# A change to a kernel

A Trainium2 kernel in raw Bass. Each change is traced through the code before it is run; then its result is given, and at the end why.

## The inputs

From the reference program:

~~~python
kernel_name = 'mk_adaln_d2_jaxref_r8_c41b63'
~~~

The reference program's inputs, by name, type and shape:

~~~text
L0_attn_x: float32 [8, 512, 128]
L0_attn_Wq: float32 [128, 128]
L0_attn_bq: float32 [128]
L0_attn_Aq: float32 [8, 128]
L0_attn_Bq: float32 [128, 8]
L0_attn_Wk: float32 [128, 128]
L0_attn_bk: float32 [128]
L0_attn_Ak: float32 [8, 128]
L0_attn_Bk: float32 [128, 8]
L0_attn_Wv: float32 [128, 128]
L0_attn_bv: float32 [128]
L0_attn_Av: float32 [8, 128]
L0_attn_Bv: float32 [128, 8]
L0_attn_Wo: float32 [128, 128]
L0_attn_bo: float32 [128]
L0_attn_Ao: float32 [8, 128]
L0_attn_Bo: float32 [128, 8]
L0_ffn_w_router: float32 [8, 128]
L0_ffn_W1: float32 [8, 512, 128]
L0_ffn_b1: float32 [8, 512]
L0_ffn_W2: float32 [8, 128, 512]
L0_ffn_b2: float32 [8, 128]
L0_ffn_Ws1: float32 [512, 128]
L0_ffn_bs1: float32 [512]
L0_ffn_Ws2: float32 [128, 512]
L0_ffn_bs2: float32 [128]
L0_c: float32 [8, 128]
L0_wmod: float32 [128, 768]
L1_attn_conv_w: float32 [128, 1, 4]
L1_attn_conv_b: float32 [128]
L1_attn_Win: float32 [128, 80]
L1_attn_b_in: float32 [80]
L1_attn_Wout: float32 [16, 128]
L1_attn_b_out: float32 [128]
L1_attn_A_log: float32 [16]
L1_ffn_dw_kernel: float32 [128, 1, 3]
L1_ffn_dw_bias: float32 [128]
L1_ffn_pw_w: float32 [128, 128]
L1_ffn_pw_b: float32 [128]
L1_ffn_router_w: float32 [8, 128]
L1_ffn_router_b: float32 [8]
L1_ffn_expert_w: float32 [8, 128, 128]
L1_ffn_expert_b: float32 [8, 128]
L1_ffn_out_w: float32 [128, 128]
L1_ffn_out_b: float32 [128]
L1_ffn_norm_w: float32 [128]
L1_ffn_ff_down_w: float32 [32, 128]
L1_ffn_ff_down_b: float32 [32]
L1_ffn_ff_up_w: float32 [128, 32]
L1_ffn_ff_up_b: float32 [128]
L1_c: float32 [8, 128]
L1_wmod: float32 [128, 768]
~~~

## The kernel

This version passes the check below. Parts that the changes do not touch are left out, as marked.

~~~python
from contextlib import ExitStack
import numpy as np
import concourse.bass as bass
from concourse import mybir
P = 128
NB = 8
NT = 32
F32 = mybir.dt.float32
F32R = mybir.dt.float32r
BF16 = mybir.dt.bfloat16
I32 = mybir.dt.int32
U32 = mybir.dt.uint32
# ... lines 13 to 90 left out
def adaln_kernel(nc, x_d, p0_d, p1_d, p2_d, p3_d, w12_d, small_d, ones_d, rows_d, out_d):
    ctx = ExitStack()
    with ctx:
# ... lines 94 to 97 left out
        X = sb("X", [P, NT, P])
# ... lines 99 to 104 left out
        stats = sb("stats", [P, NT, 6])
        lnw = sb("lnw", [P, 6, NT])
# ... lines 107 to 119 left out
        HT = sb("HT", [P, NT, ROW], F32, R)
# ... lines 121 to 124 left out
        lg = sb("lg", [P, NT, 8], F32, R)
# ... lines 126 to 130 left out
        posf = sb("posf", [P, 2, NT], F32, R)
        pos = sb("pos", [P, 2, NT], U32, R)
# ... lines 133 to 341 left out
        def dve_gates(e, k, g):
# ... lines 343 to 348 left out
            e.tensor_tensor(HT[:, a:c, 131], w[:, 4, :, 4], w[:, 4, :, 5], ALU.subtract).then_inc(*k.inc("gates", g))
# ... lines 350 to 389 left out
        def scatter(e, k, first, last):
            for i in range(first, last):
                g = next(g for g, (a, c) in GROUP0.items() if a <= i < c)
                k.wait_ge("pos", g)
                k.wait_ge("gates", g)
# ... lines 395 to 399 left out
        def attention():
# ... lines 401 to 806 left out
            def pe(e, k):
# ... lines 808 to 814 left out
                def bank_d(key):
                    if len(ring_d) >= 2:
                        k.wait_ge(*ring_d[-2])
                    elif ring_d:
# ... lines 819 to 973 left out
        def ffn0():
# ... lines 975 to 1005 left out
            def sp(e, k):
# ... lines 1007 to 1025 left out
                k.wait_ge("scatter", NT - 1)
# ... lines 1027 to 1034 left out
            def pool(e, k):
# ... lines 1036 to 1050 left out
                scatter(e, k, 20, NT)
# ... lines 1052 to 1065 left out
            def act(e, k):
                def gelu(n, fc):
                    u, w = 4 * n + fc, biases(n)
                    k.wait_ge("up_mm", u)
                    if u >= 3:
                        k.wait_ge("gl_p" if low_on_pool(u - 3) else "gl", u - 3)
                    e.activation(Gf[:, u % 3], PS[:, u % 3, :], ACT.Gelu_apprx_tanh,
                                 bias=w[:, fc:fc + 1]).then_inc(*k.inc("gelu", u))
                    if fc % 2:
                        k.wait_ge("gelu", u)
                        if u >= 8:
                            k.wait_ge("down_mm", u - 8)
                        e.activation(Gh[:, u % 8], Gf[:, u % 3], ACT.Copy).then_inc(*k.inc("gh_a", u))
# ... lines 1079 to 1097 left out
                def logits():
                    k.wait_ge("rt_mm", NB - 1)
                    e.activation(lg[:, NT - 4:NT, :].rearrange("p t e -> p (t e)"), PS[:, where("lgt", NB - 1), 0:32],
                                 ACT.Copy).then_inc(*k.inc("lgt", NB - 1))
                xh(0)
                for n in range(NTILE + 2):
                    for fc in range(4):
                        if fc == 0 and n >= 2:
                            out(n - 2)
                        if n < NTILE:
                            gelu(n, fc)
# ... lines 1109 to 1122 left out
            def dve(e, k):
# ... lines 1124 to 1175 left out
                def halves(n, fc):
# ... lines 1177 to 1179 left out
                    if fc % 2 == 0:
                        k.wait_ge("gelu", u)
                        e.tensor_copy(Gh[:, u % 8], Gf[:, u % 3]).then_inc(*k.inc("gh", u))
                        k.wait_own("gh")
                    elif not low_on_pool(u):
# ... lines 1185 to 1246 left out
            def pe(e, k):
# ... lines 1248 to 1258 left out
                def features():
                    k.wait_ge("htok", NB - 1)
                    bk = misc("hTf", NB - 1, "hTf", NB - 1)
                    for t in range(4):
                        m = e.transpose(PS[:, bk, t * P:(t + 1) * P], HT[:, NT - 4 + t, 0:P], ident)
# ... lines 1264 to 1277 left out
                def up(n, fc):
# ... lines 1279 to 1282 left out
                    if u >= 3:
                        k.wait_ge("gelu", u - 3)
# ... lines 1285 to 1315 left out
                k.wait_ge("gelu", 4 * NTILE - 1)
# ... lines 1317 to 1335 left out
        LNG = {0: (0, 4), 1: (4, 12), 2: (12, NT)}
# ... lines 1337 to 1361 left out
        def ssm():
# ... lines 1363 to 1493 left out
            def dve(e, k):
# ... lines 1495 to 1508 left out
                def combine(b):
                    k.wait_ge("ygs", b)
                    e.tensor_tensor(xtiles(b), xtiles(b), yg[:, b, :, 0], ALU.add).then_inc(*k.inc("x_b", b))
                    k.wait_own("x_b")
                    dve_ln_var(e, k, "s", b, X, 1e-5, True)
# ... lines 1514 to 1531 left out
                for b in range(NB + 3):
                    if b < NB:
                        combine(b)
# ... lines 1535 to 1566 left out
                e.scalar_tensor_tensor(T(10), PS[:, 2, :], cv[:, 1:2], T(9), ALU.add, ALU.mult).then_inc(*k.inc("scan"))
                k.wait_ge("ch")
                e.tensor_tensor(XCl[:, 0], T(10), XCh[:, 0].bitcast(F32), ALU.subtract).then_inc(*k.inc("clow"))
                for j, (hf, t) in enumerate(YJ):
                    xv = X[:, 16 * hf + t:16 * hf + 16:4, :]
                    k.wait_ge("y_mm", j)
                    e.tensor_tensor(xv, xv, PS[:, YB[j % 5], :].rearrange("p (b n) -> p b n", b=4), ALU.add).then_inc(
                        *k.inc("ys", j))
                    if j == 3:
                        k.wait_own("ys")
                        dve_bn_group(e, k, 0)
            def pe(e, k):
                def zt(b):
                    k.wait_ge("z_a", "s", b)
                    k.wait_ge("z_p", "s", b)
                    if b >= 3:
                        k.wait_ge("hT", "s", b - 3)
                    for t in range(4):
                        m = e.transpose(PS[:, 5 + b % 3, t * P:(t + 1) * P], Zs[:, b % 4, t, :], ident)
                    m.then_inc(*k.inc("zt_mm", "s", b))
                def proj(b):
                    c = slice(112 - 16 * b, 240 - 16 * b)
                    k.wait_ge("xl", "s", b)
                    for i in range(3):
                        m = product(e, PS[:, i, :], (WPh[:, i, c], WPl[:, i, c]), (XCh[:, b % 3], XCl[:, b % 3]),
                                    b == 0, b == NB - 1)
                    m.then_inc(*k.inc("proj_mm", b))
                pe_rows(e, mf[:, 1, 2], 3).then_inc(*k.inc("row_mm", 1, 2))
                k.wait_ge("ga1")
                pe_rows(e, mf[:, 1, 5], 3).then_inc(*k.inc("row_mm", 1, 5))
                zt(0)
                zt(1)
                for b in range(NB):
                    if b + 2 < NB:
                        zt(b + 2)
                    proj(b)
                    if b == 2:
                        k.wait_ge("p3")
                        k.wait_ge("gb1")
                        e.matmul(PS[:, 3, 0:1], W["pwT"], W["dwb"], start=True, stop=True).then_inc(*k.inc("pwb_mm"))
                k.wait_ge("hT", "s", NB - 1)
                k.wait_ge("ones")
                k.wait_ge("bg1l")
                k.wait_ge("wog1l")
                k.wait_ge("pwb")
                for j, (hf, t) in enumerate(YJ):
                    o, c = PS[:, YB[j % 5], :], slice(4 * hf, 4 * hf + 4)
                    if j >= 5:
                        k.wait_ge("ys", j - 5)
                    e.matmul(o, ones[:], BGp[:, c, :], start=True, stop=False)
                    if j == 0:
                        k.wait_ge("ch")
                    e.matmul(o, XCh[:, 0, t * P:(t + 1) * P], WOGh[:, c, :], start=False, stop=False)
                    e.matmul(o, XCh[:, 0, t * P:(t + 1) * P], WOGl[:, c, :], start=False, stop=False)
                    if j == 0:
                        k.wait_ge("clow")
                    e.matmul(o, XCl[:, 0, t * P:(t + 1) * P], WOGh[:, c, :], start=False, stop=True).then_inc(*k.inc("y_mm", j))
            return pe, dve, act, pool, sp
        parts_c = ssm()
        def ffn1():
            D = ExitStack()
            Z = sb("Zd", [P, 2, 4, P], F32, D)
            Hd = sb("Hd", [P, 3, 514], F32, D)
            Hdh = sb("Hdh", [P, 2, 514], F32R, D)
            Hdl = sb("Hdl", [P, 2, 514], F32R, D)
            X1 = sb("X1", [P, NB, 512], F32, D)
            X1h = sb("X1h", [P, NB, 512], F32R, D)
            X1l = sb("X1l", [P, NB, 512], F32R, D)
            FUG = sb("FUG", [P, 8, P], F32, D)
            DG = stage[:].rearrange("p a n -> p (a n)")[:, 0:1024].rearrange("p (b n) -> p b n", b=8)
            sx = sb("sx", [P, 2, 512], F32, D)
            lg = sb("lg1", [P, NT, 8], F32, D)
            wk = sb("wk1", [P, 5, NT, 8], F32, D)
            gt = sb("gt1", [P, NT, 8], F32, D)
            ye = sb("ye", [P, 4, 8, P], F32, D)
            cb = sb("cb", [P, 2, 4, P], F32, D)
            cT = sb("cT", [P, 2, 512], F32, D)
            hs = sb("hs", [P, 2, 4, P], F32, D)
            hT = sb("hT1", [P, 2, 512], F32, D)
            ff = sb("ff", [P, 2, 512], F32, D)
# ... lines 1647 to 1653 stand in the diff
            bank = {}
            where = lambda *key: bank.get(key, 4)
            def sp(e, k):
                for b in range(NB):
                    k.wait_ge("x_o", b)
                    e.dma_start(out_d[:, 4 * b:4 * b + 4, :], xtiles(b)).then_inc(*k.dma("out"))
                k.wait_own("out")
            def pool(e, k):
                def rms(b):
                    a = 4 * b
                    me, mo, ve, vo = (stats[:, a:a + 4, i] for i in (1, 4, 2, 5))
                    m, d, v, _, rs, _ = (lnw[:, i, a:a + 4] for i in range(6))
                    k.wait_ge("bn", "r", b)
                    e.tensor_tensor(m, me, me, ALU.mult)
                    e.tensor_tensor(d, mo, mo, ALU.mult)
                    e.tensor_tensor(v, ve, vo, ALU.add).then_inc(*k.inc("p"))
                    k.wait_own("p")
                    e.tensor_tensor(d, m, d, ALU.add)
                    e.tensor_scalar(v, v, 1.0 / 128, 1e-6, ALU.mult, ALU.add).then_inc(*k.inc("p"))
                    k.wait_own("p")
                    e.tensor_scalar(d, d, 0.5, None, ALU.mult).then_inc(*k.inc("p"))
                    k.wait_own("p")
                    e.tensor_tensor(v, v, d, ALU.add).then_inc(*k.inc("p"))
                    k.wait_own("p")
                    e.tensor_tensor(rs, v, half[:, 0:4], ALU.pow).then_inc(*k.inc("ln_rs", "r", b))
                def z(b):
                    k.wait_ge("ln_nm", "g", lng(b))
                    if b >= 2:
                        k.wait_ge("zt_mm", "d", b - 2)
                    for t in (2, 3):
                        m = normal(e, Z[:, b % 2, t, :], 4 * b + t)
                    m.then_inc(*k.inc("z_p", "d", b))
                def x1(b):
                    k.wait_ge("sx", b)
                    e.tensor_tensor(X1[:, b], sx[:, b % 2], Hd[:, b % 3, 2:514], ALU.add).then_inc(*k.inc("x1s", b))
                def shift(b):
                    k.wait_ge("z_a", "d", b)
                    e.tensor_tensor(xtiles(b), xtiles(b), GF[:, b:b + 1, :].to_broadcast([P, 4, P]), ALU.add).then_inc(
                        *k.inc("xg", b))
                def last_weights(i):
                    if i == 0:
                        e.tensor_tensor(FUG[:], GB1[:], W["fuT"].unsqueeze(1).to_broadcast([P, 8, P]), ALU.mult).then_inc(
                            *k.inc("fu"))
                    elif i == 1:
                        k.wait_own("fu")
                        e.tensor_scalar(FUG[:], FUG[:], 0.25, None, ALU.mult).then_inc(*k.inc("fug"))
                    else:
                        k.wait_ge("gbn")
                        for b in range(4 * (i - 2), 4 * (i - 1)):
                            m = e.tensor_scalar(DG[:, b], ident, cl[:, b:b + 1], None, ALU.mult)
                        m.then_inc(*k.inc("dg", i))
                e.memset(Hd[:, :, 0:2], 0.0).then_inc(*k.inc("const", "hd0"))
                z(0)
                pool_ln_group(e, k, 1)
# ... lines 1708 to 1714 stand in the diff
                        e.tensor_tensor(GF, GB1[:], W["fubB"].unsqueeze(1).to_broadcast([P, 8, P]), ALU.mult).then_inc(
                            *k.inc("gf"))
                    if p in front:
                        x1(front[p])
                    if p == 1:
                        k.wait_own("gf")
                    if 2 <= p < 6:
                        last_weights(p - 2)
                    if p % 2 == 0 and 0 <= p // 2 - 2 < NB:
                        rms(p // 2 - 2)
                    if p % 2 and p // 2 < NB:
                        shift(p // 2)
            def act(e, k):
                def z(b):
                    k.wait_ge("ln_nm", "g", lng(b))
                    if b >= 2:
                        k.wait_ge("zt_mm", "d", b - 2)
                    for t in (0, 1):
                        m = normal_act(e, Z[:, b % 2, t, :], 4 * b + t)
                    m.then_inc(*k.inc("z_a", "d", b))
                def hidden(b):
                    k.wait_ge("zt_mm", "d", b)
                    k.wait_ge("const", "hd0")
                    if b >= 3:
                        k.wait_ge("x1s", b - 3)
                    e.activation(Hd[:, b % 3, 2:514], PS[:, where("zd", b), :], ACT.Identity, bias=mf[:, 1, 3, b:b + 1],
                                 scale=mf[:, 1, 4, b:b + 1]).then_inc(*k.inc("hT", "d", b))
                    k.wait_ge("hT", "d", b)
                    if b >= 2:
                        k.wait_ge("pw_mm", b - 2)
                    e.activation(Hdh[:, b % 2], Hd[:, b % 3], ACT.Copy).then_inc(*k.inc("hh", "d", b))
                def silu(b):
                    k.wait_ge("pw_mm", b)
                    k.wait_ge("pwb")
                    if b >= 2:
                        k.wait_ge("x1s", b - 2)
                    e.activation(sx[:, b % 2], PS[:, where("pw", b), :], ACT.Silu, bias=cl[:, 8:9]).then_inc(*k.inc("sx", b))
                def x1h(b):
                    k.wait_ge("x1s", b)
                    e.activation(X1h[:, b], X1[:, b], ACT.Copy).then_inc(*k.inc("x1h", b))
                def tanh(g):
                    a, c = GROUP[g]
                    d = wk[:, 4, a:c, 5]
                    k.wait_ge("tdiff", g)
                    e.activation(d, d, ACT.Tanh, scale=0.5).then_inc(*k.inc("tanh", g))
                def expert(u):
                    k.wait_ge("y1_mm", u)
                    if u >= 4:
                        k.wait_ge("comb", u // 2 - 2)
                    o = 2 * (u % 2)
                    e.activation(ye[:, u % 4].rearrange("p e n -> p (e n)"), flat(PS[:, o:o + 2, :]),
                                 ACT.Silu).then_inc(*k.inc("ye", u))
                def turned(b):
                    k.wait_ge("ct_mm", b)
                    if b >= 2:
                        k.wait_ge("out_mm", b - 2)
                    e.activation(cT[:, b % 2], PS[:, where("ct", b), :], ACT.Copy).then_inc(*k.inc("cT", b))
                def norm(b):
                    k.wait_ge("ln_rs", "r", b)
                    if b >= 2:
                        k.wait_ge("hr_mm", b - 2)
                    for t in range(4):
                        m = e.activation(hs[:, b % 2, t], tiles(where("out", b))[:, t], ACT.Copy,
                                         scale=lnw[:, 4, 4 * b + t:4 * b + t + 1])
                    m.then_inc(*k.inc("hs", b))
                def hr(b):
                    k.wait_ge("hr_mm", b)
                    if b >= 2:
                        k.wait_ge("fo_mm", b - 2)
                    e.activation(hT[:, b % 2], PS[:, where("hr", b), :], ACT.Copy).then_inc(*k.inc("hrT", b))
                def gelu(b):
                    k.wait_ge("fd_mm", b)
                    if b >= 2:
                        k.wait_ge("fo_mm", b - 2)
                    e.activation(ff[:, b % 2], PS[:, where("fd", b), :], ACT.Gelu, bias=W["fdb"]).then_inc(*k.inc("ff", b))
                z(0)
                e.activation(scr[:, 3:4], half[:, 0:1], ACT.Silu)
                hidden(0)
# ... lines 1793 to 1822 stand in the diff
                    if b >= 2:
                        k.wait_ge("pw_mm", b - 2)
                    e.tensor_tensor(Hdl[:, b % 2], Hd[:, b % 3], Hdh[:, b % 2].bitcast(F32),
                                    ALU.subtract).then_inc(*k.inc("hl", "d", b))
                def x1l(b):
                    k.wait_ge("x1h", b)
                    e.tensor_tensor(X1l[:, b], X1[:, b], X1h[:, b].bitcast(F32), ALU.subtract).then_inc(*k.inc("x1l", b))
                def logits(b):
                    k.wait_ge("rt_mm", "d", b)
                    e.tensor_tensor(lg[:, 4 * b:4 * b + 4], PS[:, where("r1", b), 0:32].rearrange("p (t e) -> p t e", t=4),
                                    W["rb1B"].unsqueeze(1).to_broadcast([P, 4, 8]), ALU.add).then_inc(*k.inc("lg", "d", b))
                def best(g):
                    a, c = GROUP[g]
                    k.wait_own("lg")
                    dve_top1(e, k, lg[:, a:c], wk[:, :, a:c])
                def second(g):
                    a, c = GROUP[g]
                    w = wk[:, :, a:c]
                    dve_top2(e, k, lg[:, a:c], w)
                    e.tensor_tensor(w[:, 4, :, 5], w[:, 4, :, 0], w[:, 4, :, 1], ALU.subtract).then_inc(*k.inc("tdiff", g))
                def gates(g):
                    a, c = GROUP[g]
                    w = wk[:, :, a:c]
                    d, w1, w2 = (w[:, 4, :, i] for i in (5, 6, 7))
                    k.wait_ge("tanh", g)
                    e.tensor_scalar(w1, d, 0.5, 0.5, ALU.mult, ALU.add)
                    e.tensor_scalar(w2, d, -0.5, 0.5, ALU.mult, ALU.add).then_inc(*k.inc("v"))
                    k.wait_own("v")
                    e.tensor_tensor(w[:, 0], w[:, 0], over8(w1), ALU.mult)
                    e.tensor_tensor(w[:, 1], w[:, 1], over8(w2), ALU.mult).then_inc(*k.inc("v"))
                    k.wait_own("v")
                    e.tensor_tensor(gt[:, a:c], w[:, 0], w[:, 1], ALU.add).then_inc(*k.inc("gt", g))
                def combine(p):
                    b, q = p // 2, 2 * (p % 2)
                    k.wait_ge("ye", 2 * p + 1)
                    if b >= 2:
                        k.wait_ge("ct_mm", b - 2)
                    k.wait_ge("gt", group(b))
                    for x in range(8):
                        for t in (0, 1):
                            o, y = cb[:, b % 2, q + t], ye[:, (2 * p + t) % 4, x]
                            g = gt[:, 4 * b + q + t, x:x + 1]
                            if x == 0:
                                m = e.tensor_scalar(o, y, g, None, ALU.mult)
                            else:
                                k.wait_ge("cs", p, x - 1, t)
                                m = e.scalar_tensor_tensor(o, y, g, o, ALU.mult, ALU.add)
                            m.then_inc(*(k.inc("cs", p, x, t) if x < 7 or t == 0 else k.inc("comb", p)))
                def bn_out(b):
                    k.wait_ge("out_mm", b)
                    for t in range(4):
                        m = e.bn_stats(stats[:, 4 * b + t, :], tiles(where("out", b))[:, t])
                    m.then_inc(*k.inc("bn", "r", b))
                def final(b):
                    k.wait_ge("fo_mm", b)
                    k.wait_ge("xg", b)
                    e.tensor_tensor(xtiles(b), tiles(where("fo", b)), xtiles(b), ALU.add).then_inc(*k.inc("x_o", b))
                dve_bn_group(e, k, 1)
                k.wait_ge("ewh")
                e.tensor_tensor(EWl, W["ewT"], EWh.bitcast(F32), ALU.subtract).then_inc(*k.inc("ewl"))
                low(0)
                dve_bn_group(e, k, 2)
                x1l(0)
# ... lines 1886 to 1911 stand in the diff
                    if len(uses) >= 4:
                        k.wait_ge(*uses[-4])
                    bank[what, b] = 4 + len(uses) % 4
                    uses.append(free)
                    return bank[what, b]
                def transposes(bk, src):
                    for t in range(4):
                        m = e.transpose(PS[:, bk, t * P:(t + 1) * P], src[:, t], ident)
                    return m
                def zt(b):
                    k.wait_ge("z_a", "d", b)
                    k.wait_ge("z_p", "d", b)
                    transposes(misc("zd", b, "hT", "d", b), Z[:, b % 2]).then_inc(*k.inc("zt_mm", "d", b))
                def pw(b):
                    k.wait_ge("pwl")
                    k.wait_ge("hl", "d", b)
                    bk = misc("pw", b, "sx", b)
                    for j in range(3):
                        m = product(e, PS[:, bk, :], (PWh[:, j], PWl[:, j]),
                                    (Hdh[:, b % 2, j:j + 512], Hdl[:, b % 2, j:j + 512]), j == 0, j == 2)
                    m.then_inc(*k.inc("pw_mm", b))
                def route(b):
                    k.wait_ge("x1s", b)
                    bk = misc("r1", b, "lg", "d", b)
                    for t in range(4):
                        m = e.matmul(PS[:, bk, 8 * t:8 * t + 8], X1[:, b, t * P:(t + 1) * P], W["rw1T"],
                                     start=True, stop=True)
                    m.then_inc(*k.inc("rt_mm", "d", b))
                def expert(u):
                    b, q = u // 4, u % 4
                    k.wait_ge("ewl")
                    k.wait_ge("rwp")
                    k.wait_ge("x1l", b)
                    if u >= 2:
                        k.wait_ge("ye", u - 2)
                    h, l = X1h[:, b, q * P:(q + 1) * P], X1l[:, b, q * P:(q + 1) * P]
                    for j in (0, 1):
                        o = PS[:, 2 * (u % 2) + j, :]
                        eh, el = (w[:, 512 * j:512 * j + 512] for w in (EWh, EWl))
                        e.matmul(o, ones[:], rwp[:, 512 * j:512 * j + 512], start=True, stop=False)
                        e.matmul(o, h, eh, start=False, stop=False)
                        e.matmul(o, h, el, start=False, stop=False)
                        m = e.matmul(o, l, eh, start=False, stop=True)
                    m.then_inc(*k.inc("y1_mm", u))
                def ct(b):
                    k.wait_ge("comb", 2 * b + 1)
                    transposes(misc("ct", b, "cT", b), cb[:, b % 2]).then_inc(*k.inc("ct_mm", b))
                def out(b):
                    k.wait_ge("cT", b)
                    bk = misc("out", b, "hs", b)
                    e.matmul(PS[:, bk, :], ones[:], rwp[:, 1024:1152].unsqueeze(1).to_broadcast([P, 4, P]),
                             start=True, stop=False)
                    for t in range(4):
                        o = PS[:, bk, t * P:(t + 1) * P]
                        e.matmul(o, cT[:, b % 2, t * P:(t + 1) * P], W["owT"], start=False, stop=False)
                        m = e.matmul(o, X1[:, b, t * P:(t + 1) * P], ident, start=False, stop=t == 3)
                    m.then_inc(*k.inc("out_mm", b))
                def hr(b):
                    k.wait_ge("hs", b)
                    transposes(misc("hr", b, "hrT", b), hs[:, b % 2]).then_inc(*k.inc("hr_mm", b))
                def fd(b):
                    k.wait_ge("hrT", b)
                    k.wait_ge("fdn")
                    bk = misc("fd", b, "ff", b)
                    e.matmul(PS[:, bk, :], fdn[:].rearrange("p a h -> p (a h)"), hT[:, b % 2], start=True, stop=True).then_inc(*k.inc("fd_mm", b))
                def fo(b):
                    k.wait_ge("ff", b)
                    k.wait_ge("fug")
                    k.wait_ge("dg", 3)
                    bk = misc("fo", b, "x_o", b)
                    for t in range(4):
                        o = PS[:, bk, t * P:(t + 1) * P]
                        e.matmul(o, hT[:, b % 2, t * P:(t + 1) * P], DG[:, b], start=True, stop=False)
                        m = e.matmul(o, ff[:, b % 2, t * P:(t + 1) * P], FUG[:, b], start=False, stop=True)
                    m.then_inc(*k.inc("fo_mm", b))
# ... lines 1987 to 1993 stand in the diff
                        expert(2 * p)
                    if p - 1 in front:
                        route(front[p - 1])
                    if p % 2 == 0:
# ... lines 1998 to 2015 stand in the diff
        LAST = (lambda e: e.drain(), lambda e: e.memset(scr[:, 0:1], 0.0),
                lambda e: e.activation(scr[:, 1:2], half[:, 0:1], ACT.Copy), lambda e: e.memset(scr[:, 2:3], 0.0),
                lambda e: e.drain())
        def part(st, i, e, k):
            stages[st][i](e, k)
            if 1 <= st <= 3:
                end_stage(e, k, st, LAST[i])
                meet(e, k, st)
        def program(i, e):
            k = Signals(e, book)
            for st in range(5):
                part(st, i, e, k)
        for st in range(5):
            book.stage = max(st, 1)
            for i in range(5):
                part(st, i, Dry(), Signals(Dry(), book))
        book.counted()
        block = ctx.enter_context(nc.Block())
        @block.tensor
        def _(e):
            program(0, e)
        @block.vector
        def _(e):
            program(1, e)
        @block.scalar
        def _(e):
            program(2, e)
        @block.gpsimd
        def _(e):
            program(3, e)
        @block.sync
        def _(e):
            program(4, e)
def kernel(**inputs):
    import concourse.bacc as bacc
    from concourse.bass_utils import run_bass_kernel_spmd
    I = {k: np.asarray(v) for k, v in inputs.items()}
    col = lambda a: np.asarray(a).reshape(-1, 1)
    rows = lambda a: np.broadcast_to(np.asarray(a).reshape(1, -1), (P, np.asarray(a).size))
    z = lambda *s: np.zeros(s, np.float32)
    bd = z(P, 8, P)
    for b in range(8):
        bd[16 * b:16 * b + 16, b, :] = I["L1_attn_Wout"]
    bin_ = I["L1_attn_b_in"]
    b5 = np.stack([np.tile(v, 8) for v in (bin_[0:16], bin_[16:48:2], bin_[17:48:2], bin_[48:80:2], bin_[49:80:2])], 1)
    W1 = np.concatenate([I["L0_ffn_W1"], I["L0_ffn_Ws1"][None]], 0)
    b1 = np.concatenate([I["L0_ffn_b1"], I["L0_ffn_bs1"][None]], 0)
    W2 = np.concatenate([I["L0_ffn_W2"], I["L0_ffn_Ws2"][None]], 0)
    b2 = np.concatenate([I["L0_ffn_b2"], I["L0_ffn_bs2"][None]], 0)
    w12 = np.stack([W1.transpose(2, 0, 1), W2.reshape(9, P, 4, P).transpose(3, 0, 2, 1).reshape(P, 9, 512)], 2)
    w12 = np.concatenate([w12.reshape(P, 9, 1024), b1.reshape(9, 4, P).transpose(2, 0, 1), b2.T[:, :, None], z(P, 9, 3)], 2)
    turn = np.arange(P).reshape(8, 2, 8).transpose(1, 2, 0).reshape(-1)
    parts = {
        "c": np.concatenate([I["L0_c"].T, I["L1_c"].T], 1), "wmod0": I["L0_wmod"], "ident": np.eye(P, dtype=np.float32),
        "bq": col(I["L0_attn_bq"][turn]), "bk": col(I["L0_attn_bk"][turn]),
        "WqT": I["L0_attn_Wq"].T[:, turn], "WkT": I["L0_attn_Wk"].T[:, turn], "WvT": I["L0_attn_Wv"].T, "WoT": I["L0_attn_Wo"].T,
        "bv": col(I["L0_attn_bv"]), "boB": rows(I["L0_attn_bo"]),
        "krow": rows(512.0 * np.arange(8, dtype=np.float32)), "jrow": rows(np.arange(NSLOT, dtype=np.float32)),
        "erow": rows(4096.0 * np.arange(8, dtype=np.float32)),
        "rowid": 64.0 * np.arange(P, dtype=np.float32)[:, None] + 2.0 * np.arange(NT, dtype=np.float32) + 1.0,
        "spare": 8192.0 + 4.0 * np.arange(P, dtype=np.float32)[:, None] + np.arange(4, dtype=np.float32),
        "before": np.triu(np.ones((P, P), np.float32), 1), "ones": np.ones((P, P), np.float32),
        "wr0": I["L0_ffn_w_router"].T, "desc": rows(np.arange(8, 0, -1).astype(np.float32)),
        "wmod1": I["L1_wmod"], "convw": I["L1_attn_conv_w"][:, 0, :], "convb": col(I["L1_attn_conv_b"]),
        "Win": I["L1_attn_Win"], "bin5": b5, "Alog": col(np.tile(I["L1_attn_A_log"], 8)), "WoutBD": bd.reshape(P, -1),
        "boutB": rows(I["L1_attn_b_out"]), "dw": I["L1_ffn_dw_kernel"][:, 0, :], "dwb": col(I["L1_ffn_dw_bias"]),
        "pwT": I["L1_ffn_pw_w"].T, "pwb": col(I["L1_ffn_pw_b"]), "rw1T": I["L1_ffn_router_w"].T,
        "rb1B": rows(I["L1_ffn_router_b"]), "ewT": I["L1_ffn_expert_w"].transpose(2, 0, 1).reshape(P, -1),
        "owT": I["L1_ffn_out_w"].T, "nw": col(I["L1_ffn_norm_w"]), "fdT": I["L1_ffn_ff_down_w"].T, "fdb": col(np.tile(I["L1_ffn_ff_down_b"], 4)),
        "fuT": np.tile(I["L1_ffn_ff_up_w"].T, (4, 1)), "fubB": rows(I["L1_ffn_ff_up_b"]),
    }
    small = z(8, 8, P)
    for i, n in enumerate("qkvo"):
        small[0:8, i] = I[f"L0_attn_A{n}"]
        small[0:8, 4 + i] = I[f"L0_attn_B{n}"].T[:, turn if n in "qk" else np.arange(P)]
    arrays = {"x": np.ascontiguousarray(I["L0_attn_x"].reshape(NT, P, P).transpose(1, 0, 2))}
    for i, pack in ((0, PACK0), (1, PACK1), (2, PACK2), (3, PACK3)):
        arrays[f"p{i}"] = np.ascontiguousarray(np.concatenate([parts[n].reshape(P, w) for n, w in pack], 1))
    arrays["w12"] = np.ascontiguousarray(w12)
    arrays["small"] = small.reshape(8, -1)
# ... lines 2096 to 2099 left out
    args.append(nc.dram_tensor("out_0", (P, NT, P), F32, kind="ExternalOutput").ap())
# ... lines 2101 to 2104 left out
~~~

## The check

Each version is built for the chip and then run in the instruction-level simulator with its race detector on. The run must end, and the outputs must be finite and agree with the reference within bounds. A version can fail by a data race, a semaphore race, a deadlock, NaN or inf, wrong values, a read of memory that it has not written, or a refusal by the build. The simulator fills memory that was never written with NaN and refuses most reads of bytes that still belong to an earlier tile.

## Change 1, to the kernel above

~~~diff
--- before.py
+++ after.py
@@ -1647,7 +1647,8 @@
             D.close()
             flat = lambda t: t.rearrange("p a n -> p (a n)")
             HEAD, NP = 1, 2 * NB
-            GROUP = {0: (0, 4), 1: (4, 16), 2: (16, NT)}
+            GROUP = {0: (0, 4), 1: (4, 8), 2: (8, 16), 3: (16, NT)}
+            CHOICE = {0: 0, 2: 1, 4: 2, 8: 3}
             group = lambda b: next(g for g, (a, c) in GROUP.items() if a <= 4 * b < c)
             lng = lambda b: next(g for g, (a, c) in LNG.items() if a <= 4 * b < c)
             front = {p: p + HEAD for p in range(NB - HEAD)}
@@ -1708,7 +1709,7 @@
                 z(1)
                 x1(0)
                 pool_ln_group(e, k, 2)
-                for p in range(NP + 5):
+                for p in range(NP + 6):
                     if p + 1 in front:
                         z(front[p + 1])
                     if p == 0:
@@ -1793,30 +1794,30 @@
                 z(1)
                 silu(0)
                 x1h(0)
-                for p in range(NP + 5):
+                for p in range(NP + 6):
                     if p in front:
                         hidden(front[p])
+                    if p % 2 and 0 <= p // 2 - 2 < NB:
+                        norm(p // 2 - 2)
+                    if p % 2 == 0 and 0 <= p // 2 - 3 < NB:
+                        hr(p // 2 - 3)
                     if p < NP:
                         expert(2 * p)
+                    if p in CHOICE:
+                        tanh(CHOICE[p])
                     if p + 1 in front:
                         z(front[p + 1])
                     if p - 1 in front:
                         x1h(front[p - 1])
-                    if p % 2 and 0 <= p // 2 - 2 < NB:
-                        hr(p // 2 - 2)
                     if p < NP:
                         expert(2 * p + 1)
                     if p in front:
                         silu(front[p])
-                    if p in (0, 3, 8):
-                        tanh((0, 3, 8).index(p))
                     if p % 2:
                         if 0 <= p // 2 - 1 < NB:
                             turned(p // 2 - 1)
-                        if 0 <= p // 2 - 2 < NB:
-                            gelu(p // 2 - 2)
-                    elif 0 <= p // 2 - 2 < NB:
-                        norm(p // 2 - 2)
+                    elif 0 <= p // 2 - 3 < NB:
+                        gelu(p // 2 - 3)
             def dve(e, k):
                 def low(b):
                     k.wait_ge("hh", "d", b)
@@ -1886,26 +1887,23 @@
                 logits(0)
                 best(0)
                 second(0)
-                for p in range(NP + 5):
+                for p in range(NP + 6):
+                    if p and p in CHOICE:
+                        best(CHOICE[p])
+                        second(CHOICE[p])
+                    if p - 1 in CHOICE:
+                        gates(CHOICE[p - 1])
+                    if p % 2 == 0 and 0 <= p // 2 - 2 < NB:
+                        bn_out(p // 2 - 2)
                     if p in front:
                         low(front[p])
+                    if 1 <= p <= NP:
+                        combine(p - 1)
                     if p - 1 in front:
                         x1l(front[p - 1])
                         logits(front[p - 1])
-                    if p == 0:
-                        gates(0)
-                    if p in (3, 7):
-                        best(1 + p // 7)
-                        second(1 + p // 7)
-                    if p in (3, 8):
-                        gates(1 + p // 8)
-                    if p % 2 == 0:
-                        if 0 <= p // 2 - 2 < NB:
-                            bn_out(p // 2 - 2)
-                        if 0 <= p // 2 - 3 < NB:
-                            final(p // 2 - 3)
-                    if 1 <= p <= NP:
-                        combine(p - 1)
+                    if p % 2 and 0 <= p // 2 - 3 < NB:
+                        final(p // 2 - 3)
             def pe(e, k):
                 uses = []
                 def misc(what, b, *free):
@@ -1987,7 +1985,7 @@
                 zt(0)
                 pw(0)
                 route(0)
-                for p in range(NP + 5):
+                for p in range(NP + 6):
                     if p in front:
                         zt(front[p])
                     if p < NP:
@@ -1998,18 +1996,18 @@
                         if 0 <= p // 2 - 2 < NB:
                             out(p // 2 - 2)
                         if 0 <= p // 2 - 3 < NB:
-                            fo(p // 2 - 3)
-                    elif 0 <= p // 2 - 2 < NB:
-                        hr(p // 2 - 2)
+                            fd(p // 2 - 3)
+                    elif 0 <= p // 2 - 3 < NB:
+                        fo(p // 2 - 3)
                     if p < NP:
                         expert(2 * p + 1)
                     if p in front:
                         pw(front[p])
                     if p % 2:
+                        if 0 <= p // 2 - 2 < NB:
+                            hr(p // 2 - 2)
                         if 0 <= p // 2 - 1 < NB:
                             ct(p // 2 - 1)
-                        if 0 <= p // 2 - 2 < NB:
-                            fd(p // 2 - 2)
             return pe, dve, act, pool, sp
         parts_d = ffn1()
         stages = [parts_0, parts_a, parts_b, parts_c, parts_d]
~~~

### Trace

1. Hunks in order.
- GROUP gets four groups, (0,4), (4,8), (8,16), (16,32). CHOICE = {0:0, 2:1, 4:2, 8:3} is new. Both index `lg`, `wk`, `gt` and the signals `tdiff`, `tanh`, `gt`.
- Pool: loop range NP+5 becomes NP+6.
- ACT: same range; `norm` moves to the start of odd trips, `hr` to the start of even trips one later, `tanh` follows CHOICE, and `gelu` moves to even trips. This touches `hs`, `hT`, `ff`.
- DVE: `best`, `second`, `gates` follow CHOICE; `bn_out` moves earlier; `combine` goes before `x1l` and `logits`; `final` moves to odd trips.
- PE: same range; `fd` goes to even trips, `fo` to odd trips, `hr` after `pw` and before `ct`. This changes the order of banks 4 to 7.

2. Do all blocks get every step? NP = 16, so p runs 0..21. PE: ct(b) at 2b+3, out(b) at 2b+4, hr(b) at 2b+5, fd(b) at 2b+6, fo(b) at 2b+7. Block 7 gives 17, 18, 19, 20, 21. ACT: turned 17, norm 19, hr and gelu 20. DVE: bn_out(7) at 18, final(7) at 21. Pool: rms(7) at 18. `shift(p // 2)` runs at p = 1..15, once per block. The extra Pool trip adds no call. Complete.

3. Are logits present before each choice? `logits(front[p - 1])` makes block p at trip p, with block 0 before the loop. best(1) at p=2 needs block 1, made at 1. best(2) at p=4 needs blocks 2 and 3, made at 2 and 3. best(3) at p=8 needs 4..7, the last made at 7. `k.wait_own("lg")` in `best` orders the read after the write.

4. Are gates present before `combine`? gates(0), (1), (2), (3) run at p = 1, 3, 5, 9. At p=1 combine(0) has b=0, group 0. At p=3 combine(2) has b=1, group 1. At p=5 combine(4) has b=2, group 2. At p=9 combine(8) has b=4, group 3. In each trip `gates(CHOICE[p - 1])` stands earlier. combine(1) at p=2 still uses group 0, and combine(7) at p=8 uses group 2. `k.wait_ge("gt", group(b))` closes it for all.

5. Can the tanh handshake cycle? ACT p=2 runs expert(4) and then waits `tdiff` 1, made at the start of DVE p=2. DVE first finishes trip 1, where x1l(1) needs x1h(1), ACT p=1, and combine(0) needs ye 1, ACT p=0. None depends on ACT after tanh(1). At p=8 tanh(3) follows expert(16), which needs comb 6 from DVE p=7. DVE p=9 waits tanh 3. No cycle. The `wk` slices of groups are disjoint, and the gates read `w[:, 0]` after the round trip tdiff, tanh.

6. The PE ring: use n takes bank 4+n%4 and waits for the release of use n-4. The sequence is 0 zd0, 1 pw0, 2 r0; p0: 3 zd1, 4 pw1; p1: 5 zd2, 6 r1, 7 pw2; p2: 8 zd3, 9 r2, 10 pw3; p3: 11 zd4, 12 r3, 13 pw4, 14 ct0; p4: 15 zd5, 16 r4, 17 out0, 18 pw5; p5: 19 zd6, 20 r5, 21 pw6, 22 hr0, 23 ct1; p6: 24 zd7, 25 r6, 26 out1, 27 fd0, 28 pw7; p7: 29 r7, 30 fo0, 31 hr1, 32 ct2; p8: 33 out2, 34 fd1; p9: 35 fo1, 36 hr2, 37 ct3.

7. Could an early release wait on later PE work? Use 10 waits lg1, DVE p1 end. Use 13 waits lg2, DVE p2 end: that needs x1h(2), which follows tanh(1), already possible by step 5. Use 16 waits lg3. Use 17 waits sx4, ACT p3 end. Use 18 waits cT0, ACT p3 end. Each is produced from PE work already issued.

8. Trip 5: pw6 (use 21) waits hs 0. norm(0) at ACT p5 needs ln_rs 0, from rms(0) at Pool p4, from bn 0 at DVE p4, from out_mm 0 at PE p4. Pool p4 first needs sx5, from pw5 at PE p4. ACT's preceding hidden(6) needs zt(6), use 19, earlier in PE p5. Then hr0 waits sx5 and hs0, and ct1 waits hT6 and comb 3, DVE p4. All move.

9. Trip 6: zd7 waits lg5, DVE p5 end, whose combine(4) needs gates(2), hence tanh(2) of ACT p4. r6 waits sx6. out1 (use 26) waits hrT 0: ACT p6 runs hidden(7) from use 24 and then hr(0), before expert(12). fd0 waits cT1 and hrT 0. pw7 waits hT7 and hl 7; DVE p6 must pass bn_out(1), which needs out_mm 1, already issued as use 26. That order, out before pw on PE and bn_out before low on DVE, is compatible.

10. Trips 7 and 8: fo0 (use 30) waits hs 1, norm(1) at ACT p7, from rms(1) at Pool p6. It also waits ff 0, ACT p6 end, from fd_mm 0. hr1 waits ff 0. ct2 waits sx7 and comb 5. out2 waits lg7, DVE p7 end. fd1 (use 34) waits x_o 0: final(0) is at the end of DVE p7 and needs fo_mm 0 and xg 0, Pool p1. It closes.

11. Steady and tail: fo(b) waits the release of hr(b), which is hrT b; hr(b) waits ct's cT b; ct waits out's hs; out waits fd's ff; fd(b) waits fo's x_o b-1, DVE one trip earlier. At the end out7 waits ff5, fd6 waits x_o5, fo6 waits hrT6, hr7 waits cT7, fd7 waits hs7, fo7 waits ff6. All come earlier.

12. Are double buffers still covered? `hT`: hr(2) at ACT p10 waits fo_mm 0, the last reader, PE p7. `ff` has the same guard. `hs`: norm(2) waits hr_mm 0. `cT`: turned(b) waits out_mm b-2. `cb`: combine waits ct_mm b-2, PE two trips before. `ye`: expert(u) on ACT waits comb u//2-2. DVE now runs combine ahead of x1l, yet its wait is ye 2p-1 of ACT trip p-1. `Hdl` waits pw_mm b-2.

13. PSUM: the out bank is read by DVE `bn_out` and then ACT `norm`. The Trainium skill, in "PSUM — Partial Sum Buffer", says two engines in one bank and quadrant collide, reads included. Here bn, rms and ln_rs put norm wholly after bn_out, and the hs release follows both. The expert banks are 0..3, apart from the ring.

14. `lnw` and `stats`: bn_out(0) and rms(0) rewrite tiles 0..3 only after the chain z, zt, pw, expert, out, so the LayerNorm reads are done. The same chain holds for later blocks. `final` still waits `xg`, which follows both z readers. The output DMA still waits `x_o`.

15. The code of the signal book and the top-two helpers is left out; the printed keys stay in increasing order per signal on one engine, and group keys 0..3 are all produced. No allocation grows and no operand changes shape beyond the smaller group slices.

16. No fault was found. The riskiest access is the ring reuse by out1 at trip 6, closed by `k.wait_ge(*uses[-4])` on hrT 0 with ACT `hr` placed before `expert(2 * p)`. The forecast is a pass.

Verdict before the run: it passes the check (chance of passing: 93 in 100).

### Result

The version passed the check. It also gave the right result on a Trainium2 chip.

## Why change 1 passed

A near version deadlocked:

~~~text
DeadlockException: Deadlock detected!
simulate(): machine quiescent with 24 timeline(s) still parked — deadlock:
  core 0 I-10737: parked on SemWait { wait: SyncWait { sync_type: semaphore, id: 100, ant_name: Some("s_p0_xt_mm_ga1_pw_mm"), wait_mode: sem_ge_imm, wait_value: Some(50), wait_reg: None }, receive_overhead_ns: 8 }
  core 0 I-12537: parked on SemWait { wait: SyncWait { sync_type: semaphore, id: 109, ant_name: Some("s_x5_yt_pwb_mm_sx"), wait_mode: sem_ge_imm, wait_value: Some(50), wait_reg: None }, receive_overhead_ns: 35 }
[cut]
~~~

From that version to this one:

~~~diff
--- before.py
+++ after.py
@@ -1649,5 +1649,5 @@
             HEAD, NP = 1, 2 * NB
             GROUP = {0: (0, 4), 1: (4, 8), 2: (8, 16), 3: (16, NT)}
-            CHOICE = {2: 1, 4: 2, 8: 3}
+            CHOICE = {0: 0, 2: 1, 4: 2, 8: 3}
             group = lambda b: next(g for g, (a, c) in GROUP.items() if a <= 4 * b < c)
             lng = lambda b: next(g for g, (a, c) in LNG.items() if a <= 4 * b < c)
@@ -1814,6 +1814,4 @@
                     if p in front:
                         silu(front[p])
-                    if p == 0:
-                        tanh(0)
                     if p % 2:
                         if 0 <= p // 2 - 1 < NB:
@@ -1891,9 +1889,7 @@
                 second(0)
                 for p in range(NP + 6):
-                    if p in CHOICE:
+                    if p and p in CHOICE:
                         best(CHOICE[p])
                         second(CHOICE[p])
-                    if p == 0:
-                        gates(0)
                     if p - 1 in CHOICE:
                         gates(CHOICE[p - 1])
~~~

The easiest place to break was the first gate exchange at `p == 0`. ACT's `silu(1)` waits `k.wait_ge("pw_mm", b)`. PE's `pw(1)` waits `k.wait_ge("hl", "d", b)`. DVE signals that in `low(front[p])`, and `gates(0)` waits `k.wait_ge("tanh", g)`.

In the near version DVE ran `if p == 0: gates(0)` ahead of `low(1)`, while ACT ran `tanh(0)` after `silu(1)`. The cycle was gates(0), tanh(0), silu(1), pw(1), low(1), gates(0). The two parked waits, on `s_p0_xt_mm_ga1_pw_mm` and `s_x5_yt_pwb_mm_sx`, fit `silu(1)` and Pool's `x1(1)`. The pairing is likely, since the message names no lines and the values 50 cannot be decoded from the print.

This version breaks the cycle on both sides. `CHOICE` with `0: 0` puts `tanh(0)` after `expert(0)`, before `silu(1)`. `if p - 1 in CHOICE` puts `gates(0)` in trip 1, after `low(1)`. By the printed order either move alone opens this cycle (not run). The kernel before the change also put `tanh(0)` late, but its `low(front[p])` stood before `gates(0)`.

The rule comes from two places. The code gives the waits. The Trainium skill, in "PSUM — Partial Sum Buffer", gives strict FIFO queues for ScalarE and VectorE, so a blocked wait holds all later work there.

The trace in hindsight. The forecast was right. Steps 5 to 11 carried it: the recount of the ring gives the same uses, such as out1 as use 26 waiting hrT 0 and fd1 as use 34 waiting x_o 0. The gap is in steps 5 and 7. They test tanh(1), tanh(2) by way of step 9, and tanh(3), but not `tanh(0)` against `gates(0)`, `low(1)` and `pw(1)`, which is where the near version stopped. Step 16 named the ring reuse at trip 6 as riskiest instead. Step 15 left the signal book and the top-two helpers unseen; the simulator pass settles that doubt for the simulator, and the chip's right result covers its own run.

To carry over. When a change reorders calls on several in-order engines that wait on each other, trace the first trip too: for each cross-engine exchange, check that no wait stands ahead of work on its own queue that the awaited signal depends on.
